# A change to a kernel

A Trainium2 kernel in raw Bass. Each change is traced through the code before it is run; then its result is given, and at the end why.

## The inputs

The reference program's inputs, by name, type and shape:

~~~text
x: float32 [32, 128, 128]
ctx_1024: float32 [32, 128, 128]
mask_1_bf0: bool [1]
mask_BxS2_fk0: float32 [32, 128]
L0_xattn_Wq: float32 [128, 128]
L0_xattn_Wk: float32 [128, 128]
L0_xattn_Wv: float32 [128, 128]
L0_xattn_Wo: float32 [128, 128]
L0_ffn_g1: float32 [128]
L0_ffn_be1: float32 [128]
L0_ffn_mix_w: float32 [128, 128]
L0_ffn_mix_b: float32 [128]
L0_ffn_g2: float32 [128]
L0_ffn_be2: float32 [128]
L0_ffn_router_w: float32 [128, 8]
L0_ffn_w1: float32 [8, 128, 512]
L0_ffn_b1: float32 [8, 512]
L0_ffn_w2: float32 [8, 512, 128]
L0_ffn_b2: float32 [8, 128]
L1_xattn_Wq: float32 [128, 128]
L1_xattn_Wk: float32 [128, 128]
L1_xattn_Wv: float32 [128, 128]
L1_xattn_Wo: float32 [128, 128]
L1_ffn_w1: float32 [512, 128]
L1_ffn_b1: float32 [512]
L1_ffn_w2: float32 [128, 512]
L1_ffn_b2: float32 [128]
L2_xattn_Wq: float32 [128, 128]
L2_xattn_bq: float32 [128]
L2_xattn_Wk: float32 [8, 128]
L2_xattn_bk: float32 [8]
L2_xattn_Wv: float32 [8, 128]
L2_xattn_bv: float32 [8]
L2_xattn_Wo: float32 [128, 128]
L2_xattn_bo: float32 [128]
L2_ffn_m1: float32 [128, 64]
L2_ffn_m2: float32 [64, 8, 64]
L2_ffn_mb: float32 [8, 64]
L2_ffn_w1: float32 [128, 8, 64]
L2_ffn_w2: float32 [64, 8, 128]
L2_ffn_b2: float32 [128]
L3_xattn_w_input: float32 [1, 128]
L3_xattn_dot_scale: float32 [128]
L3_ffn_Wg: float32 [8, 128]
L3_ffn_W1: float32 [8, 128, 512]
L3_ffn_W2: float32 [8, 256, 128]
~~~

## The kernel

This version passes the check below. Parts that the changes do not touch are left out, as marked.

~~~python
import concourse.bass as bass
from concourse import mybir
from contextlib import ExitStack
F32 = mybir.dt.float32
F32R = mybir.dt.float32r
BF16 = mybir.dt.bfloat16
F16 = mybir.dt.float16
FP8 = mybir.dt.float8e4
U32 = mybir.dt.uint32
ALU = mybir.AluOpType
ACT = mybir.ActivationFunctionType
AX = mybir.AxisListType
NB = 32
S = 128
D = 128
TOK = NB * S
GB = 4
GT = GB * S
HALF = GT // 2
NG = NB // GB
# ... lines 21 to 26 left out
LN_EPS = 1e-5
START = 1
CAPACITY = TOK * 2 * 5 // 4 // 8
class Steps:
    def __init__(self, eng, sem):
        self.eng, self.sem, self.base, self.n = eng, sem, 0, 0
    def start(self, base):
        self.base, self.n = base, 0
    def did(self, ins):
        ins.then_inc(self.sem, 1)
        self.n += 1
    def wait(self):
        self.eng.wait_ge(self.sem, self.base + self.n)
    def link(self, ins):
        self.did(ins)
        self.wait()
class Core:
    pass
def end_stage(nc, sems):
    nc.clear_and_free_semaphores(sems)
    nc.all_engine_barrier()
def multi_head_attention(nc, core, name, wq, wk, wv, wo, rope=False, shared_kv=None,
                         load_rest=None, experts=None):
    kd = DH if shared_kv else D
    kheads = 1 if shared_kv else NH
    if rope:
        K1, K2, X, Q1, Q2, V = range(6)
        PLACE = {V: 0, K1: 1, K2: 2, X: 3, Q1: 4, Q2: 5}
# ... lines 55 to 63 stand in the diff
    dve_steps = 2 * (GB * 4 + GB + (2 if rope else 0) + (GB if shared_kv else 0))
    CREDIT = 2
    ctx = ExitStack()
    with ctx:
        def sb(what, shape, dt):
            return ctx.enter_context(nc.sbuf_tensor(f"{name}_{what}", shape, dt))
        def pb(what, dt=F32):
            return ctx.enter_context(nc.psum_tensor(f"{name}_{what}", [128, 2048 // mybir.dt.size(dt)], dt))
        sems = []
        def sem(what):
            sems.append(nc.alloc_semaphore(name=f"{name}_{what}"))
            return sems[-1]
        q_stack = [sb(f"q_stack{i}", [WITH_MAX, NH, HALF], BF16) for i in range(4)]
        k_stack = [sb(f"k_stack{i}", [WITH_MAX, kheads, HALF], BF16) for i in range(4)]
        ctxT = [sb(f"ctxT{i}", [D, GT], F32) for i in range(2)]
        v_pad = [sb(f"v_pad{i}", [S, GB, kheads, VW], F32) for i in range(2)]
        probsT = [sb(f"probsT{i}", [S, NH, S], F32) for i in range(2)]
        k_f = sb("k_f", [kd, GT], F32)
        q_f = sb("q_f", [D, GT], F32)
        raw = [sb(f"raw{i}", [D, 1, 512], F32) for i in range(2)] if experts else None
        rot_f = sb("rot_f", [D, GT], F32) if rope else None
        k_parts = sb("k_parts", [kd, 3, GT], BF16)
        q_parts = sb("q_parts", [D, 3, GT], BF16)
        split_r = sb("split_r", [D, GT], F32)
        stats = sb("stats", [S, GB, 6], F32)
        mv = sb("mv", [S, GB, 2], F32)
        rstd = sb("rstd", [S, GB], F32)
        xn = sb("xn", [S, GB, D], F32)
# ... lines 92 to 111 left out
        mt_copied = sem("mt_copied")
        max_loaded = [sem(f"max_loaded{i}") for i in range(2)]
# ... lines 114 to 123 left out
        x_added = sem("x_added")
# ... lines 125 to 143 left out
        PIECES = 16
        def loop_of(eng):
            return eng.Fori(0, NG // 2)
        block = ctx.enter_context(nc.Block())
        @block.sync
        def _(sp):
            def load_ctx(g, p, at):
                if not (isinstance(g, int) and g < 2):
                    sp.wait_ge(prep_ready, U * (g - 1))
                sp.dma_start(ctxT[p][:, :], core.ctxT_dram[:, bass.ds(at * GT, GT)]).then_inc(ctx_loaded[p], 16)
            def store(g, p, parts, dram, split, written, again):
                sp.wait_ge(split, g + 1)
                for half in range(2):
                    to = dram[p][half].rearrange("i r t -> r i t")
                    now = parts[:, :, half * HALF:(half + 1) * HALF]
                    sp.dma_start(to[:, 0:3, :], now).then_inc(written, 16)
                    if again:
                        sp.dma_start(to[:, 3:5, :], now[:, 0:2, :]).then_inc(written, 16)
            def stack_half(g, p, half):
                slot = 2 * p + half
                if not (isinstance(g, int) and g < 2):
                    sp.wait_ge(pv_done, CREDIT + GB * g - 6 + 2 * half)
                for dest, dram, heads, step, written in ((k_stack[slot], core.k_scratch[kd], kheads, 0, kw_done),
                                                         (q_stack[slot], core.q_scratch, NH, 1, qw_done)):
                    core.settle(sp)
                    sp.wait_ge(written, 32 * (1 + step) * (g + 1))
                    rows = dram[p][half].rearrange("i (d h) t -> (i d) (h t)", h=heads)
                    span = rows.shape[1]
                    three = bass.AP(tensor=rows.tensor, offset=rows.offset,
                                    ap=[[span, 3 * DH], [step * DH * span, 3], [1, span]])
                    if isinstance(g, int) and g == 0 and half == 0 and step == 0:
                        sp.wait_ge(ones_done, 4)
                    sp.dma_start(dest[0:COMBO, :, :].rearrange("r h t -> r (h t)"), three)\
                        .then_inc(stack_loaded[slot], 16)
            def fetch(e, p):
                if experts:
                    if not isinstance(e, int):
                        sp.wait_ge(raw_split, e - 1)
                    sp.dma_start(raw[p][:, :, :], experts[0][:, bass.ds(e, 1), :]).then_inc(raw_loaded[p], 16)
            def prep(g, p, nxt):
# ... lines 184 to 190 stand in the diff
            prep(1, 1, 2)
            if load_rest:
                load_rest(sp)
            fetch(0, 0)
            fetch(1, 1)
            with sp.Fori(0, NG // 2 - 1) as it:
                for gg in range(2):
                    g = it * 2 + gg + 2
                    prep(g, gg, core.wrapped(it * 2 + gg + 3))
                    fetch(g, gg)
            prep(NG, 0, 1)
            sp.wait_ge(ctx_loaded[1], 16 * (NG // 2 + 1))
        def split_rest(eng, own, src, parts, rows, g, use, lead, done):
            eng.wait_ge(lead, g + 1)
            eng.wait_ge(prep_free, U * g + use + 1)
            core.settle(eng)
            own.link(eng.tensor_tensor(split_r[0:rows, :], src[:, :], parts[:, 0, :], ALU.subtract))
            core.settle(eng)
            own.link(eng.tensor_copy(parts[:, 1, :], split_r[0:rows, :]))
            core.settle(eng)
            eng.tensor_tensor(parts[:, 2, :], split_r[0:rows, :], parts[:, 1, :], ALU.subtract).then_inc(done, 1)
            eng.wait_ge(done, g + 1)
            core.settle(eng)
        def values(eng, g, p):
            eng.wait_ge(prep_ready, U * g + V + 1)
            if isinstance(g, int) and g == 0:
                eng.wait_ge(fill_done, 2)
            else:
# ... lines 219 to 221 left out
            dst = v_pad[p][:, :, :, 0:DH]
            if shared_kv:
                ins = eng.tensor_tensor(dst[:, :, 0, :], src[:, :, 0, :],
                                        shared_kv[2][:, None, :].to_broadcast([S, GB, DH]), ALU.add)
            else:
                ins = eng.copy(dst, src)
            ins.then_inc(prep_free, 1)
        def may_overwrite(eng, g, split, written, copies):
            if not (isinstance(g, int) and g == 0):
                eng.wait_ge(split, g)
                eng.wait_ge(written, 32 * copies * g)
                core.settle(eng)
        @block.gpsimd
        def _(pool):
            own = Steps(pool, pool_own)
            for n, t in enumerate(k_stack):
                pool.memset(t[64:WITH_MAX, :, :], 1.0).then_inc(ones_done, 1)
                pool.wait_ge(ones_done, n + 1)
            for t in v_pad:
                own.did(pool.memset(t[:, :, :, :], 0.0))
            own.wait()
            for t in v_pad:
                pool.memset(t[:, :, :, DH:DH + 1], 1.0).then_inc(fill_done, 1)
            def inverse_deviation(g):
                pool.wait_ge(stats_done, g + 1)
                core.settle(pool)
                own.link(pool.tensor_scalar(rstd[:, :], mv[:, :, 1], LN_EPS, None, ALU.add))
                pool.tensor_tensor(rstd[:, :], rstd[:, :], core.minus_half[:, 0:GB], ALU.pow)\
# ... lines 250 to 255 stand in the diff
            split_rest(pool, own, q_f, q_parts, D, 1, QL, q_lead, q_split)
            first = own.n
            steps = 1 + 2 * 2 + (experts is not None)
# ... lines 259 to 267 stand in the diff
                        pool.wait_ge(raw_loaded[gg], 16 * (it + 1))
                        core.settle(pool)
                        own.link(pool.tensor_copy(lead, raw[gg][:, :, :]))
                        core.settle(pool)
                        pool.tensor_tensor(rest, raw[gg][:, :, :], lead.bitcast(F32), ALU.subtract)\
                            .then_inc(raw_split, 1)
                    assert own.n == steps
        @block.scalar
        def _(act):
            scale = float(DH) ** -0.5
            def take_x(g):
                act.wait_ge(prep_ready, U * g + X + 1)
                if not (isinstance(g, int) and g == 0):
                    act.wait_ge(prep_ready, U * (g - 1) + QL + 1)
                act.copy(xnT[:, :], prep_bank[:, :]).then_inc(prep_free, 1)
            def copy_max(b, q):
                act.wait_ge(mt_ready, b + 1)
                act.copy(max_partsT[q % 2][:, :], wo_bank16[0:96, 0:S]).then_inc(mt_copied, 1)
                act.wait_ge(mt_copied, b + 1)
                at = (q % 2) * S
                act.dma_start(q_stack[q // 2 % 4][COMBO:WITH_MAX, :, at:at + S],
                              max_partsT[q % 2][0:3 * NH, :])\
                    .then_inc(max_loaded[q % 2], 16)
            def exps(b, n, c):
                act.wait_ge(st_ready, 4 * b + c + 1)
                if c == 0:
                    act.wait_ge(pv_done, b + CREDIT - 1)
                act.activation(probsT[n % 2][:, c * HQ:(c + 1) * HQ, :], st_bank[c % 2][:, :].rearrange(
# ... lines 296 to 299 left out
                act.copy(out_nT[:, :], t_bank[:, 0:S]).then_inc(ot1_copied, 1)
            def copy_outT(b):
                act.wait_ge(pv_done, b + CREDIT)
                act.wait_ge(t4_ready, START + b)
                act.copy(outT[:, :, :].rearrange("p a q -> p (a q)"), pv_bank[:, :]).then_inc(ot_copied, 1)
            def take_projection(g, use, dst, parts, rows, bias, split, written, copies, lead):
                act.wait_ge(prep_ready, U * g + use + 1)
                core.settle(act)
                may_overwrite(act, g, split, written, copies)
                for to, done in ((dst[:, :], lead), (parts[:, 0, :], prep_free)):
                    if shared_kv:
                        ins = act.activation(to, prep_bank[0:rows, :], ACT.Identity, bias=bias)
                    else:
                        ins = act.copy(to, prep_bank[0:rows, :])
                    ins.then_inc(done, 1)
            def take(use, g, p):
                if use == X:
                    take_x(g)
                elif use == V and not shared_kv:
                    values(act, g, p)
                elif not rope and use == K1:
                    take_projection(g, K1, k_f, k_parts, kd, shared_kv and shared_kv[1], k_split, kw_done, 1, k_lead)
                elif not rope and use == Q1:
                    take_projection(g, Q1, q_f, q_parts, D, shared_kv and shared_kv[0], q_split, qw_done, 2, q_lead)
            act.sem_inc(exp_done, CREDIT)
            act.sem_inc(ot1_copied, START)
            for g in range(2):
# ... lines 327 to 350 stand in the diff
            own.did(dve.memset(max_parts[:, :], 0.0))
            dve.sem_inc(x_added, START)
            dve.memset(pv_bank[:, :], 1.0).then_inc(pv_done, CREDIT)
            own.wait()
            def statistics(at):
                for j in range(GB):
                    own.did(dve.bn_stats(stats[:, j, :], core.x_tile(at * GB + j)))
                own.wait()
                core.settle(dve)
                for j in range(GB):
                    last = dve.bn_aggr(mv[:, j, :], stats[:, j, :])
                last.then_inc(stats_done, 1)
            def normalise(g, at):
                dve.wait_ge(rstd_done, g + 1)
                dve.wait_ge(stats_done, g + 1)
                if not (isinstance(g, int) and g == 0):
                    dve.wait_ge(prep_ready, U * (g - 1) + X + 1)
                for j in range(GB):
                    last = dve.tensor_scalar(xn[:, j, :], core.x_tile(at * GB + j), mv[:, j, 0:1],
                                             rstd[:, j:j + 1], ALU.subtract, ALU.mult)
                last.then_inc(xn_done, 1)
            def rotate(g, use, dst, parts, split, written, copies, lead):
                first = use in (K1, Q1)
                table, into = (core.rope_cos, dst) if first else (core.rope_sin, rot_f)
                dve.wait_ge(prep_ready, U * g + use + 1)
                if first:
                    may_overwrite(dve, g, split, written, copies)
# ... lines 378 to 385 left out
            def prep(use, g, p):
                if use == V and shared_kv:
                    values(dve, g, p)
                elif rope and use in (K1, K2):
                    rotate(g, use, k_f, k_parts, k_split, kw_done, 1, k_lead)
                elif rope and use in (Q1, Q2):
                    rotate(g, use, q_f, q_parts, q_split, qw_done, 2, q_lead)
            def row_max(b, c):
                dve.wait_ge(s_ready, 4 * b + c + 1)
                dve.tensor_reduce(neg_max[:, c * HQ:(c + 1) * HQ], s_bank[c % 2][:, :].rearrange(
                    "q (a k) -> q a k", a=HQ), AX.X, ALU.max, negate=True).then_inc(max_done, 1)
            def split_max(b):
                dve.wait_ge(max_done, 4 * (b + 1))
                if not (isinstance(b, int) and b == 0):
                    dve.wait_ge(mt_ready, b)
                own.link(dve.tensor_copy(max_parts[:, 0:NH], neg_max[:, :]))
                own.link(dve.tensor_tensor(max_r[:, :], neg_max[:, :], max_parts[:, 0:NH], ALU.subtract))
                own.link(dve.tensor_copy(max_parts[:, NH:2 * NH], max_r[:, :]))
                dve.tensor_tensor(max_parts[:, 2 * NH:3 * NH], max_r[:, :], max_parts[:, NH:2 * NH],
                                  ALU.subtract).then_inc(m_split, 1)
                dve.wait_ge(m_split, b + 1)
            def divide(b):
                dve.wait_ge(t4_ready, START + b + 1)
                dve.wait_ge(t1_ready, START + b)
                out = t_bank[:, :].rearrange("q (c a v) -> q c a v", a=HQ, c=4)
                sums = rsum[:, :].rearrange("q (c a) -> q c a", c=4)
                own.link(dve.reciprocal(sums, out[:, :, :, DH]))
                dve.tensor_tensor(out_n[:, :].rearrange("q (c a d) -> q c a d", c=4, a=HQ), out[:, :, :, 0:DH],
                                  sums[:, :, :, None].to_broadcast([S, 4, HQ, DH]), ALU.mult).then_inc(o_norm, 1)
            def add_bias(b):
                if shared_kv:
                    own.did(dve.tensor_tensor(core.x_tile(b - 1), core.x_tile(b - 1), shared_kv[3], ALU.add))
            def add_x(b):
                if shared_kv:
                    own.wait()
                dve.wait_ge(wo_ready, START + b + 1)
                dve.tensor_tensor(core.x_tile(b - 1), core.x_tile(b - 1), wo_bank[:, 0:D], ALU.add)\
                    .then_inc(x_added, 1)
            for g in range(2):
                statistics(g)
                normalise(g, g)
                for use in range(U - g):
                    prep(use, g, g)
                    if use == KL and g == 0:
# ... lines 430 to 436 stand in the diff
            head = own.n
            with loop_of(dve) as it:
# ... lines 439 to 463 stand in the diff
            add_bias(NB)
            add_x(NB)
        @block.tensor
        def _(pe):
            def scores(b, n, c):
                slot, at = n // 2 % 4, (n % 2) * S
                if c == 0 and n % 2 == 0:
                    rounds = 1 + n // (2 * GB) + (0 if isinstance(b, int) else scores.it)
                    pe.wait_ge(stack_loaded[slot], STACKED * rounds)
                if not (isinstance(b, int) and b == 0 and c < 2):
                    pe.wait_ge(max_done, 4 * b + c - 1)
                for a in range(HQ):
                    h = c * HQ + a
                    last = pe.matmul(s_bank[c % 2][:, a * S:(a + 1) * S], q_stack[slot][0:COMBO, h, at:at + S],
                                     k_stack[slot][0:COMBO, h % kheads, at:at + S], start=True, stop=True)
                last.then_inc(s_ready, 1)
            def scoresT(b, n, c):
                pe.wait_ge(exp_done, 4 * b + c - 1 + CREDIT)
                if c == 0:
                    pe.wait_ge(max_loaded[n % 2], PIECES * (4 * scores.it + n // 2 + 1))
                slot, at = n // 2 % 4, (n % 2) * S
                for a in range(HQ):
                    h = c * HQ + a
                    last = pe.matmul(st_bank[c % 2][:, a * S:(a + 1) * S], k_stack[slot][:, h % kheads, at:at + S],
                                     q_stack[slot][:, h, at:at + S], start=True, stop=True)
                last.then_inc(st_ready, 1)
            def probs_v(b, n, c):
                pe.wait_ge(exp_done, 4 * b + c + 1 + CREDIT)
                if c == 0:
                    pe.wait_ge(ot_copied, b + 1)
                p = n // GB % 2
                for a in range(HQ):
                    h = c * HQ + a
                    last = pe.matmul(pv_bank[a * VW:(a + 1) * VW, c * S:(c + 1) * S],
                                     v_pad[p][:, n % GB, h % kheads, :], probsT[n % 2][:, h, :], start=True, stop=True)
                if c == 3:
# ... lines 500 to 507 stand in the diff
                pe.wait_ge(ot1_copied, START + b)
                for a in range(HQ):
                    last = pe.transpose(t_bank[:, a * S:(a + 1) * S], outT[:, a, :], core.ident[:, :])
                last.then_inc(t4_ready, 1)
            def transpose_out(b):
                pe.wait_ge(o_norm, b + 1)
                pe.transpose(t_bank[:, 0:S], out_n[:, :], core.ident[:, :]).then_inc(t1_ready, 1)
            def project_out(b):
                pe.wait_ge(ot1_copied, START + b + 1)
# ... lines 517 to 523 stand in the diff
                    pe.wait_ge(prep_free, U * g + use)
                if use == K1:
                    pe.wait_ge(ctx_loaded[p], 16 * rounds)
                if use in (K1, K2) and use is not None:
                    w = wk[0] if use == K1 else wk[1]
                    ins = pe.matmul(prep_bank[0:kd, :], w, ctxT[p][:, :], start=True, stop=True)
                elif use == X:
                    pe.wait_ge(xn_done, g + 1)
                    for j in range(GB):
                        ins = pe.transpose(prep_bank[:, j * S:(j + 1) * S], xn[:, j, :], core.ident[:, :])
                elif use == V:
                    for j in range(GB):
                        ins = pe.matmul(prep_bank[:, j * D:(j + 1) * D], ctxT[p][:, j * S:(j + 1) * S], wv,
                                        start=True, stop=True)
                else:
                    w = wq[0] if use == Q1 else wq[1]
                    ins = pe.matmul(prep_bank[:, :], w, xnT[:, :], start=True, stop=True)
                ins.then_inc(prep_ready, 1)
            for started in (t4_ready, t1_ready, wo_ready):
                pe.sem_inc(started, START)
            for g in range(2):
                for use in range(U - g):
                    prep(g, g, 1, use)
            for c in range(4):
                scores(0, 0, c)
# ... lines 549 to 580 stand in the diff
    end_stage(nc, sems)
class Norm:
    def __init__(self, core, sb, sem, own, per_group=1):
        self.core, self.own, self.per = core, own, per_group
        self.stats = sb("stats", [S, GB, 6], F32)
        self.mv = sb("mv", [S, GB, 2], F32)
        self.rstd = sb("rstd", [S, GB], F32)
        self.stats_done = sem("stats_done")
        self.rstd_done = sem("rstd_done")
    def statistics(self, dve, tiles):
        for j in range(GB):
            self.own.did(dve.bn_stats(self.stats[:, j, :], tiles[j]))
        self.own.wait()
        self.core.settle(dve)
        for j in range(GB):
            last = dve.bn_aggr(self.mv[:, j, :], self.stats[:, j, :])
        last.then_inc(self.stats_done, 1)
    def inverse_root(self, pool, own, k):
        pool.wait_ge(self.stats_done, k + 1)
        self.core.settle(pool)
        own.link(pool.tensor_scalar(self.rstd[:, :], self.mv[:, :, 1], LN_EPS, None, ALU.add))
        pool.tensor_tensor(self.rstd[:, :], self.rstd[:, :], self.core.minus_half[:, 0:GB], ALU.pow)\
            .then_inc(self.rstd_done, 1)
    def apply(self, dve, k, tiles, outs):
        dve.wait_ge(self.rstd_done, k + 1)
        dve.wait_ge(self.stats_done, k + 1)
        for j in range(GB):
            last = dve.tensor_scalar(outs[j], tiles[j], self.mv[:, j, 0:1], self.rstd[:, j:j + 1],
# ... lines 609 to 620 left out
def first(g):
    return isinstance(g, int) and g == 0
def quantised_ffn(nc, core, name, w1T, b1, wq, bq):
    FC = 4
    ctx = ExitStack()
    with ctx:
# ... lines 627 to 639 left out
        x_added = sem("x_added")
# ... lines 641 to 646 left out
        def _(pool):
# ... lines 648 to 650 left out
            with pool.Fori(0, NG) as g:
# ... lines 652 to 654 left out
        def _(dve):
            own_d.eng = dve
            dve.sem_inc(x_added, START)
            def front(g, at):
                tiles = [core.x_tile(at * GB + j) for j in range(GB)]
                norm.statistics(dve, tiles)
# ... lines 661 to 665 left out
            with dve.Fori(0, NG) as g:
# ... lines 667 to 672 left out
                dve.tensor_tensor(x4, x4, y16[:, :, :].rearrange("t b d -> t (b d)"), ALU.add)\
                    .then_inc(x_added, 1)
                assert own_d.n == PER
        @block.scalar
        def _(act):
            def copy_xT(g, p):
                act.wait_ge(t_ready, g + 1)
                if not (isinstance(g, int) and g < 2):
# ... lines 681 to 683 left out
            with act.Fori(0, NG // 2) as it:
# ... lines 685 to 697 left out
        def _(pe):
# ... lines 699 to 709 left out
            with pe.Fori(0, NG // 2) as it:
                for p in range(2):
# ... lines 712 to 720 left out
                    pe.wait_ge(x_added, START + g)
# ... lines 722 to 728 left out
def chosen_unit_ffn(nc, core, name, m1, m2b, w1, w2, b2, to_clear):
# ... lines 730 to 734 left out
    with ctx:
# ... lines 736 to 766 left out
        x_added = sem("x_added")
# ... lines 768 to 782 left out
        def _(pool):
# ... lines 784 to 791 left out
            with pool.Fori(0, NG) as g:
# ... lines 793 to 798 left out
        def _(dve):
# ... lines 800 to 802 left out
            def statistics(at):
                norm.statistics(dve, [core.x_tile(at * GB + j) for j in range(GB)])
            def normalise(g, at):
                if not first(g):
                    dve.wait_ge(t_ready, g)
                norm.apply(dve, g, [core.x_tile(at * GB + j) for j in range(GB)],
                           [xn[:, j, :] for j in range(GB)]).then_inc(xn_done, 1)
            def mark(b, q):
# ... lines 811 to 813 left out
                dve.tensor_reduce(top[q][:, :], blocks(l_bank[q]), AX.X, ALU.max).then_inc(top_red, 1)
# ... lines 815 to 823 left out
            def add_x(b):
                dve.wait_ge(y_ready, CREDIT + b)
                dve.tensor_tensor(core.x_tile(b - 1), core.x_tile(b - 1), y_bank[:, 0:D], ALU.add).then_inc(x_added, 1)
            for g in range(2):
                statistics(g)
                normalise(g, g)
            mark(0, 0)
            head = own_d.n
            with dve.Fori(0, NG) as g:
                own_d.start(head + GB * g)
                for n in range(GB):
# ... lines 835 to 840 left out
                    if n == 2:
                        statistics(core.wrapped(g + 2))
                    if n == 3:
                        normalise(g + 2, core.wrapped(g + 2))
            add_x(NB)
        @block.scalar
        def _(act):
            def copy_xT(g, p):
                act.wait_ge(t_ready, g + 1)
                if not (isinstance(g, int) and g < 2):
                    act.wait_ge(m_ready, GB * (g - 1))
                act.copy(xnT[p][:, :], t_bank[:, :]).then_inc(t_copied, 1)
            def copy_lr(g, p):
                act.wait_ge(lr_ready, g + 1)
                if not (isinstance(g, int) and g < 2):
# ... lines 856 to 871 left out
            with act.Fori(0, NG // 2) as it:
# ... lines 873 to 881 left out
        def _(pe):
# ... lines 883 to 892 left out
            def logits(b, n, g):
# ... lines 894 to 896 left out
                if not (isinstance(b, int) and b < 2):
# ... lines 898 to 920 left out
            def result(b, q):
                pe.wait_ge(h_done, START + b + 1)
                pe.wait_ge(x_added, b + 1)
# ... lines 924 to 937 left out
            with pe.Fori(0, NG // 2) as it:
# ... lines 939 to 950 left out
def one_head_attention(nc, core, name, w_in, dot_scale):
    ctx = ExitStack()
    with ctx:
# ... lines 954 to 960 left out
        loaded = [sem(f"loaded{i}") for i in range(2)]
# ... lines 962 to 980 left out
        x_added = sem("x_added")
# ... lines 982 to 986 left out
        def _(sp):
            def load(p, at):
                sp.dma_start(ctxT[p][:, :], core.ctxT_dram[:, bass.ds(at * GT, GT)]).then_inc(loaded[p], 16)
                sp.dma_start(mask[p][:, :], core.mask_dram[bass.ds(at, 1), :].to_broadcast([S, GT])).then_inc(loaded[p], 16)
# ... lines 991 to 996 left out
            with sp.Fori(0, NG // 2 - 1) as it:
# ... lines 998 to 1002 left out
            sp.wait_ge(att_done, NG - 1)
            load(0, 0)
        @block.gpsimd
        def _(pool):
# ... lines 1007 to 1009 left out
            with pool.Fori(0, NG) as g:
# ... lines 1011 to 1013 left out
        def _(dve):
            own_d.eng = dve
            dve.sem_inc(x_added, START)
            def statistics(at):
                norm.statistics(dve, [core.x_tile(at * GB + j) for j in range(GB)])
            def normalise(g, at):
                if not first(g):
                    dve.wait_ge(t_ready, g)
                norm.apply(dve, g, [core.x_tile(at * GB + j) for j in range(GB)],
                           [xn[:, j, :] for j in range(GB)]).then_inc(xn_done, 1)
            def masked(g, p, rounds):
                dve.wait_ge(loaded[p], 32 * rounds)
                dve.wait_ge(a_ready, g + 1)
                if not (isinstance(g, int) and g < 2):
# ... lines 1028 to 1031 left out
                dve.tensor_reduce(neg_max[p][:, :], att[p][:, :, :], AX.X, ALU.max, negate=True).then_inc(max_done, 1)
            for g in range(2):
                statistics(g)
                normalise(g, g)
            masked(0, 0, 1)
            statistics(2)
            normalise(2, 2)
            head = own_d.n
            with dve.Fori(0, NG // 2) as it:
                for p in range(2):
# ... lines 1042 to 1044 left out
                    statistics(core.wrapped(g + 3))
                    dve.wait_ge(exp_done, GB * (g + 2))
                    own_d.link(dve.reciprocal(rsum[:, :], sums[p][:, :]))
                    normalise(g + 3, core.wrapped(g + 3))
# ... lines 1049 to 1052 left out
                    last.then_inc(x_added, 1)
        @block.scalar
        def _(act):
# ... lines 1056 to 1062 left out
            def exps(g, p):
                act.wait_ge(max_done, g + 1)
                if not (isinstance(g, int) and g < 2):
                    act.wait_ge(p_ready, START + g - 1)
                    act.wait_ge(x_added, START + g - 1)
# ... lines 1068 to 1075 left out
            with act.Fori(0, NG // 2) as it:
# ... lines 1077 to 1084 left out
        def _(pe):
# ... lines 1086 to 1092 left out
            def logits(g, p, rounds):
                pe.wait_ge(loaded[p], 32 * rounds)
# ... lines 1095 to 1103 left out
            def output(g, p, it):
# ... lines 1105 to 1112 left out
                pe.wait_ge(x_added, START + g)
# ... lines 1114 to 1122 left out
            with pe.Fori(0, NG // 2) as it:
# ... lines 1124 to 1128 left out
def expert_ffn(nc, core, name, w1_lead, w1_rest, w2_dram, b1, router_w, dense=None, capacity=None):
# ... lines 1130 to 1134 left out
    with ctx:
# ... lines 1136 to 1157 left out
        if capacity:
            chosen16 = sb("chosen16", [S, GB, NE], BF16)
            place = sb("place", [S, GB, NE])
            counts = sb("counts", [S, GB, NE])
            before = sb("before", [S, GB + 1, NE])
# ... lines 1163 to 1207 left out
        def _(pool):
# ... lines 1209 to 1217 left out
            with pool.Fori(0, NG // 2) as it:
                for gg in range(2):
                    g = it * 2 + gg
# ... lines 1221 to 1223 left out
                    split_r(g + 1, 1 - gg)
        @block.vector
        def _(dve):
# ... lines 1227 to 1230 left out
            def step_n(g, at, p):
                tiles = [core.x_tile(at * GB + j) for j in range(GB)]
                norm.statistics(dve, tiles)
                own.did(norm.apply(dve, g * LN, tiles, rows(xh)))
                own.wait()
                norm.statistics(dve, rows(xh))
# ... lines 1237 to 1241 left out
            def step_mix(g, at, p):
# ... lines 1243 to 1250 left out
                norm.statistics(dve, rows(x1))
            def step_r(g, at, p):
# ... lines 1253 to 1256 left out
                else:
                    tiles = [core.x_tile(at * GB + j) for j in range(GB)]
                    norm.statistics(dve, tiles)
# ... lines 1260 to 1278 left out
            def step_logits(g, at, p):
                dve.wait_ge(l_ready, g + 1)
                logits = r_bank[:, 0:GB * NE].rearrange("t (b e) -> t b e", b=GB)
                if dense:
                    own.link(dve.tensor_reduce(lmax[:, :], logits, AX.X, ALU.max))
# ... lines 1284 to 1288 left out
            def step_gates(g, at, p):
                dve.wait_ge(e_done, g + 1)
                if dense:
                    own.link(dve.tensor_reduce(psum_[:, :], pr[:, :, :], AX.X, ALU.add))
# ... lines 1293 to 1296 left out
                    if not (isinstance(g, int) and g < 2):
# ... lines 1298 to 1311 left out
            def step_capacity(g, at, p):
# ... lines 1313 to 1321 left out
                own.link(dve.tensor_tensor(place[:, :, :], both[:, 0, :, :], before[:, 0:GB, :], ALU.add))
                if not (isinstance(g, int) and g < 2):
                    dve.wait_ge(y_added, CREDIT + NE * (g - 1))
                dve.scalar_tensor_tensor(gates[p][:, :, :], place[:, :, :], float(capacity), pr[:, :, :],
# ... lines 1326 to 1346 left out
            def gate_values(i, e):
                if not (isinstance(i, int) and i < 2):
# ... lines 1349 to 1361 left out
            with dve.Fori(0, NG // 2) as it:
                own.start(head + it * core.moe_steps(dense) * 2)
                for gg in range(2):
                    g = it * 2 + gg
                    for e in range(NE):
                        if capacity:
                            gate_values(g * NE + e + 1, gg * NE + e + 1)
                        if dense and e == 0:
                            step_b2(g, g, gg)
                        for s in D_STEPS.get(e, []):
                            steps[s](g + 1, g + 1, 1 - gg)
                        add_expert(g, e, gg)
                assert own.n == core.moe_steps(dense) * 2, (own.n, head)
        @block.scalar
        def _(act):
# ... lines 1377 to 1379 left out
            def step_r(g, p):
                act.wait_ge(r_ready, g + 1)
                if not (isinstance(g, int) and g < 2):
# ... lines 1383 to 1396 left out
            def activate(i, e):
                for f in range(FC):
                    act.wait_ge(h_ready, START + HC * i + f + 1)
                    if dense:
                        if f == 0 and not (isinstance(i, int) and i < 2):
# ... lines 1402 to 1413 left out
            with act.Fori(0, NG // 2) as it:
                for gg in range(2):
                    g = it * 2 + gg
                    for e in range(NE):
                        activate(g * NE + e + 1, gg * NE + e + 1)
                        for s in A_STEPS.get(e, []):
                            steps[s](g + 1, 1 - gg)
        @block.tensor
        def _(pe):
# ... lines 1423 to 1501 left out
            with pe.Fori(0, NG // 2) as it:
                for gg in range(2):
                    g = it * 2 + gg
                    for e in range(NE):
                        hidden.group = g + (e + 1) // NE
                        hidden(g * NE + e + 1, gg * NE + e + 1, (gg + (e + 1) // NE) % 2)
                        if dense and e == 0:
                            step_b2(g, gg)
                        result(g, e)
                        for s in T_STEPS.get(e, []):
                            steps[s](g + 1, 1 - gg)
    end_stage(nc, sem.all)
def capacity_ffn(nc, core, name, w1_lead, w1_rest, w2_dram, router_w, capacity, slots_in, slots_out, out):
    NE, FC = 8, w2_dram.shape[2]
    RT = 8
    NR = NB // RT
# ... lines 1518 to 1525 left out
    with ctx:
        sb, pb, sem = names(nc, ctx, name)
        w2 = sb("w2", [128, NE, FC, D])
        stats = sb("stats", [S, NB, 6])
        mv = sb("mv", [S, NB, 2])
        rstd = sb("rstd", [S, NB])
        xn = sb("xn", [S, NB, D])
# ... lines 1533 to 1540 left out
        place = sb("place", [S, RT, NE])
# ... lines 1542 to 1546 left out
        index = sb("index", [S, 2, 2, NB], U32)
        diff = [sb(f"diff{i}", [S, RT]) for i in range(2)]
        share = sb("share", [S, 2, RT])
        gates = sb("gates", [S, 2, NB])
# ... lines 1551 to 1587 left out
        x_added = sem("x_added")
# ... lines 1589 to 1594 left out
        def _(sp):
# ... lines 1596 to 1603 left out
            sp.wait_ge(scattered, 16 * 2 * NB)
# ... lines 1605 to 1610 left out
            for g in range(NG):
                sp.wait_ge(x_added, GB * (g + 1))
                sp.dma_start(out_rows[:, g * GB:(g + 1) * GB, :],
                             core.x_group(g).rearrange("t (b d) -> t b d", b=GB)).then_inc(out_stored, 16)
            sp.wait_ge(out_stored, 16 * NG)
        @block.gpsimd
        def _(pool):
# ... lines 1618 to 1635 left out
            for b in range(NB):
                if b >= RING:
                    pool.wait_ge(x_added, b - RING + 1)
# ... lines 1639 to 1644 left out
        def _(dve):
# ... lines 1646 to 1648 left out
            def statistics(c):
                for b in range(c * RT, (c + 1) * RT):
                    own.did(dve.bn_stats(stats[:, b, :], core.x_tile(b)))
                own.wait()
                core.settle(dve)
                for b in range(c * RT, (c + 1) * RT):
                    last = dve.bn_aggr(mv[:, b, :], stats[:, b, :])
                last.then_inc(stats_done, 1)
            def normalise(c):
                dve.wait_ge(rstd_done, c + 1)
                for b in range(c * RT, (c + 1) * RT):
                    last = dve.tensor_scalar(xn[:, b, :], core.x_tile(b), mv[:, b, 0:1], rstd[:, b:b + 1],
                                             ALU.subtract, ALU.mult)
                    if b % GB == GB - 1:
                        last.then_inc(xn_done, 1)
            def choose(c):
# ... lines 1665 to 1667 left out
                for k, left in enumerate((logits, rest_l[:, :, :])):
                    own.link(dve.tensor_reduce(top[:, k, :], left, AX.X, ALU.max))
# ... lines 1670 to 1672 left out
                    own.link(dve.tensor_reduce(best[:, k, :], mark[:, :, :], AX.X, ALU.min))
# ... lines 1674 to 1681 left out
            def locate(c):
# ... lines 1683 to 1685 left out
                own.did(dve.tensor_tensor(place[:, :, :], earlier[:, 0:RT, :],
# ... lines 1687 to 1690 left out
                own.link(dve.tensor_tensor(placed[:, :, :, :], pick[c % 2][:, :, :, :],
                                           place[:, None, :, :].to_broadcast([S, 2, RT, NE]), ALU.mult))
                own.link(dve.tensor_reduce(slot[:, :, :], placed[:, :, :, :], AX.X, ALU.add))
# ... lines 1694 to 1710 left out
            statistics(0)
            statistics(1)
            normalise(0)
            normalise(1)
            choose(0)
            statistics(2)
            statistics(3)
            locate(0)
            normalise(2)
            choose(1)
            locate(1)
            normalise(3)
# ... lines 1723 to 1744 left out
            for b in range(NB):
                dve.wait_ge(gathered[b % RING], 32 * (b // RING + 1))
                for k in range(2):
# ... lines 1748 to 1751 left out
                    else:
                        ins.then_inc(x_added, 1)
        @block.scalar
        def _(act):
# ... lines 1756 to 1767 left out
            for c in range(NR):
                exponent(c)
                if 2 * c + 5 < NG:
# ... lines 1771 to 1799 left out
        def _(pe):
# ... lines 1801 to 1807 left out
            def logits(g):
                c, half = g // 2, g % 2
# ... lines 1810 to 1812 left out
                for j in range(GB):
                    at = (half * GB + j) * NE
# ... lines 1815 to 1835 left out
            def turn_slots(u):
# ... lines 1837 to 1839 left out
                else:
                    pe.wait_ge(t_copied, NG)
# ... lines 1842 to 1879 left out
def program(nc, ap, out, stages=range(8)):
    core = Core()
    ctx = ExitStack()
    with ctx:
# ... lines 1884 to 1887 left out
        x_sb = sb("x_sb", [S, (1 + NB + GB) * D])
        x_all = x_sb[:, D:(1 + NB) * D].rearrange("t (b d) -> t b d", d=D)
        core.x_tile = lambda b: x_sb[:, bass.ds((b + 1) * D, D)]
        core.wrapped = lambda g: g % NG
        core.x_group = lambda g: x_sb[:, bass.ds(g * GT + D, GT)]
        core.moe_steps = lambda dense: 37 if dense else 31
        settled = ctx.enter_context(nc.semaphore("settled"))
        core.settle = lambda eng: eng.sem_inc(settled, 1)
        core.ctxT_dram, core.ctx_dram, core.mask_dram = ap["ctxT"], ap["ctx"], ap["mask"]
        core.q_scratch = [dram(f"q_scratch{i}", (2, 5, D, HALF), BF16) for i in range(2)]
        core.k_scratch = {n: [dram(f"k_scratch{n}_{i}", (2, 3, n, HALF), BF16) for i in range(2)] for n in (D, DH)}
        slots_in, slots_out = (dram(what, (8 * CAPACITY, D), F32) for what in ("slots_in", "slots_out"))
        core.ident = sb("ident", [128, 128])
        core.ident16 = sb("ident16", [128, 128], BF16)
        core.rope_cos = sb("rope_cos", [D, S])
        core.rope_sin = sb("rope_sin", [D, S])
        core.minus_half = sb("minus_half", [128, 2 * GB])
        core.ones_row = sb("ones_row", [1, S])
        core.iota8 = sb("iota8", [S, 8])
        core.earlier = sb("earlier", [S, S], BF16)
        wide_earlier = sb("wide_earlier", [S, S])
        core.ones16 = sb("ones16", [S, S], BF16)
        core.first_tie = sb("first_tie", [128, 128], BF16)
# ... lines 1911 to 1957 left out
        with nc.Block() as block:
# ... lines 1959 to 1967 left out
            def _(pool):
                pool.memset(x_sb[:, 0:D], 0.0)
                pool.memset(x_sb[:, (1 + NB) * D:], 0.0)
# ... lines 1971 to 2011 left out
def shape_constants():
# ... lines 2013 to 2018 left out
    half = 4
# ... lines 2020 to 2023 left out
    c["rope_cos"] = np.ascontiguousarray(cos[:, d % half].T).astype(np.float32)
    c["rope_sin"] = np.ascontiguousarray((sin[:, d % half] * np.where(d < half, -1.0, 1.0)).T).astype(np.float32)
# ... lines 2026 to 2084 left out
~~~

## The check

Each version is built for the chip and then run in the instruction-level simulator with its race detector on. The run must end, and the outputs must be finite and agree with the reference within bounds. A version can fail by a data race, a semaphore race, a deadlock, NaN or inf, wrong values, a read of memory that it has not written, or a refusal by the build. The simulator fills memory that was never written with NaN and refuses most reads of bytes that still belong to an earlier tile.

## Change 1, to the kernel above

~~~diff
--- before.py
+++ after.py
@@ -55,9 +55,10 @@
     else:
         K1, X, Q1, V = range(4)
         K2 = Q2 = None
-        PLACE = {V: 0, K1: 1, X: 3, Q1: 4}
+        PLACE = {V: 0, K1: 1, X: 2, Q1: 3}
     U = V + 1
-    STATISTICS, NORMALISE = 0, 2
+    PLACES = 3
+    STATISTICS, NORMALISE = 9, 11
     def uses_at(place, g):
         return [(use, g + (1 if use == V else 2)) for use, at in PLACE.items() if at == place]
     QL, KL = (Q2, K2) if rope else (Q1, K1)
@@ -184,7 +185,7 @@
                 load_ctx(g + 1, 1 - p, nxt)
                 store(g, p, k_parts, core.k_scratch[kd], k_split, kw_done, False)
                 store(g, p, q_parts, core.q_scratch, q_split, qw_done, True)
-                for half in range(1 if isinstance(g, int) and g == NG else 2):
+                for half in range(2):
                     stack_half(g, p, half)
             load_ctx(0, 0, 0)
             prep(0, 0, 1)
@@ -250,6 +251,7 @@
                     .then_inc(rstd_done, 1)
             inverse_deviation(0)
             inverse_deviation(1)
+            inverse_deviation(2)
             pool.wait_ge(q_split, 1)
             core.settle(pool)
             split_rest(pool, own, k_f, k_parts, kd, 1, KL, k_lead, k_split)
@@ -259,9 +261,9 @@
             with loop_of(pool) as it:
                 for gg in range(2):
                     own.start(first + (it * 2 + gg) * steps)
-                    inverse_deviation(it * 2 + gg + 2)
                     split_rest(pool, own, k_f, k_parts, kd, it * 2 + gg + 2, KL, k_lead, k_split)
                     split_rest(pool, own, q_f, q_parts, D, it * 2 + gg + 2, QL, q_lead, q_split)
+                    inverse_deviation(it * 2 + gg + 3)
                     if experts:
                         e = it * 2 + gg
                         lead, rest = (t[:, bass.ds(e, 1), :] for t in experts[1:])
@@ -327,24 +329,27 @@
                 for use in range(U - g):
                     take(use, g, g)
             copy_max(0, 0)
+            copy_max(1, 1)
             with loop_of(act) as it:
                 for n in range(2 * GB):
                     b = it * (2 * GB) + n
                     def place(j):
-                        for use, g in uses_at(2 * (n % GB) + j, it * 2 + n // GB):
+                        for use, g in uses_at(PLACES * (n % GB) + j, it * 2 + n // GB):
                             take(use, g, (n // GB + (1 if use == V else 2)) % 2)
                     copy_outT(b)
                     exps(b, n, 0)
-                    copy_max(b + 1, n + 1)
                     exps(b, n, 1)
+                    copy_max(b + 2, n + 2)
                     place(0)
                     exps(b, n, 2)
                     copy_out(b)
                     exps(b, n, 3)
                     place(1)
+                    place(2)
             copy_outT(NB)
             copy_out(NB)
-            act.wait_ge(max_loaded[0], PIECES * (NB // 2 + 1))
+            for loaded in max_loaded:
+                act.wait_ge(loaded, PIECES * (NB // 2 + 1))
         @block.vector
         def _(dve):
             own = Steps(dve, dve_own)
@@ -430,7 +435,9 @@
                         split_rest(dve, own, k_f, k_parts, kd, g, KL, k_lead, k_split)
                     if use == QL and g == 0:
                         split_rest(dve, own, q_f, q_parts, D, g, QL, q_lead, q_split)
-            for b in range(2):
+            statistics(2)
+            normalise(2, 2)
+            for b in range(3):
                 for c in range(4):
                     row_max(b, c)
                 split_max(b)
@@ -439,25 +446,26 @@
                 own.start(head + it * dve_steps)
                 for n in range(2 * GB):
                     b = it * (2 * GB) + n
-                    ahead = it * 2 + n // GB + 2
+                    ahead = it * 2 + n // GB + 3
                     def place(j):
-                        at = 2 * (n % GB) + j
+                        at = PLACES * (n % GB) + j
                         if at == STATISTICS:
                             statistics(core.wrapped(ahead))
                         if at == NORMALISE:
                             normalise(ahead, core.wrapped(ahead))
                         for use, g in uses_at(at, it * 2 + n // GB):
                             prep(use, g, (n // GB + (1 if use == V else 2)) % 2)
-                    row_max(b + 2, 0)
-                    row_max(b + 2, 1)
+                    row_max(b + 3, 0)
+                    row_max(b + 3, 1)
                     divide(b)
                     add_bias(b)
                     place(0)
-                    row_max(b + 2, 2)
-                    row_max(b + 2, 3)
+                    row_max(b + 3, 2)
+                    row_max(b + 3, 3)
                     add_x(b)
-                    split_max(b + 2)
+                    split_max(b + 3)
                     place(1)
+                    place(2)
             assert own.n == dve_steps, own.n
             own.start(head + dve_steps * (NG // 2))
             divide(NB)
@@ -500,8 +508,11 @@
                     last.then_inc(pv_done, 1)
             def transpose_max(b):
                 pe.wait_ge(m_split, b + 1)
-                if not (isinstance(b, int) and b == 0):
-                    pe.wait_ge(x_added, START + b - 1)
+                if not isinstance(b, int):
+                    pe.wait_ge(mt_copied, b)
+                    pe.wait_ge(x_added, START + b - 2)
+                elif b == 1:
+                    pe.wait_ge(mt_copied, 1)
                 pe.transpose(wo_bank16[0:96, 0:S], max_parts[:, :], core.ident16[:, :]).then_inc(mt_ready, 1)
             def transpose_outT(b):
                 pe.wait_ge(ot_copied, b + 1)
@@ -517,7 +528,7 @@
                 if isinstance(b, int) and b == NB:
                     pe.wait_ge(x_added, START + b)
                 else:
-                    pe.wait_ge(mt_copied, b + 2)
+                    pe.wait_ge(mt_copied, b + 3)
                 pe.matmul(wo_bank[:, 0:D], out_nT[:, :], wo, start=True, stop=True).then_inc(wo_ready, 1)
             def prep(g, p, rounds, use):
                 if not (isinstance(g, int) and U * g + use == 0):
@@ -549,32 +560,36 @@
             for c in range(4):
                 scores(1, 1, c)
             transpose_max(0)
+            for c in range(4):
+                scores(2, 2, c)
+            transpose_max(1)
             with loop_of(pe) as it:
                 for n in range(2 * GB):
                     b = it * (2 * GB) + n
                     scores.it = it
                     def place(j):
-                        for use, g in uses_at(2 * (n % GB) + j, it * 2 + n // GB):
+                        for use, g in uses_at(PLACES * (n % GB) + j, it * 2 + n // GB):
                             ahead = n // GB + (1 if use == V else 2)
                             prep(g, ahead % 2, it + 1 + ahead // 2, use)
                     scoresT(b, n, 0)
-                    scores(b + 2, n + 2, 0)
-                    transpose_max(b + 1)
+                    scores(b + 3, n + 3, 0)
+                    transpose_max(b + 2)
                     scoresT(b, n, 1)
                     transpose_outT(b)
-                    scores(b + 2, n + 2, 1)
+                    scores(b + 3, n + 3, 1)
                     place(0)
                     scoresT(b, n, 2)
-                    scores(b + 2, n + 2, 2)
+                    scores(b + 3, n + 3, 2)
                     probs_v(b, n, 0)
                     probs_v(b, n, 1)
                     transpose_out(b)
                     scoresT(b, n, 3)
-                    scores(b + 2, n + 2, 3)
+                    scores(b + 3, n + 3, 3)
                     place(1)
                     project_out(b)
                     probs_v(b, n, 2)
                     probs_v(b, n, 3)
+                    place(2)
             transpose_outT(NB)
             transpose_out(NB)
             project_out(NB)
~~~

### Trace

1. The hunks in order.
 - Places: non-rope X 3→2 and Q1 4→3. There are three places per batch, STATISTICS at 9, NORMALISE at 11.
 - sync: `stack_half` also loads half 1 for g = NG (slot 1, `stack_loaded[1]`).
 - pool: `inverse_deviation(2)` is added up front. In the loop it becomes g+3 and follows the splits (`rstd`, `mv`, `stats_done`).
 - act: `copy_max(1, 1)` is added up front. In the loop it is b+2, after `exps(b, n, 1)`. Both `max_loaded` semaphores are waited for at the end.
 - DVE: `statistics(2)`, `normalise(2, 2)` and a third row_max/split_max come before the loop. The loop runs b+3 and groups +3.
 - PE: new waits in `transpose_max`, `mt_copied, b + 3` in `project_out`, and `scores(2)` and `transpose_max(1)` up front. The loop has scores b+3, transpose_max b+2 and `place(2)`.

2. Place order. Uses must go through `prep_bank` in the order U*g+use. Non-rope gives V(G+1), K1, X, Q1 of G+2 at 0, 1, 2, 3. Rope gives V, K1, K2, X, Q1, Q2 at 0 to 5. Batch n%4 = 0 covers 0 to 2 and n%4 = 1 covers 3 to 5. Both orders match the numbering, and all three engines call place(0), (1), (2) in that order.

3. Do the normalised rows exist in time? X(G+2) waits `xn_done, g + 1`, here G+3. For G=0 that needs `normalise(2)`, now up front; for G=1, normalise(3) at place 11 of G=0. normalise(G+3) waits `prep_ready, U * (g - 1) + X + 1`, which is X(G+2), issued at place 2 or 3 of the same G. The single `xn` is therefore read before it is rewritten.

4. Can pool's early `inverse_deviation(2)` block? It waits `stats_done` 3, which follows DVE's two group preps. Group 1 on DVE needs `k_split` and `q_split` at 1, and DVE makes those itself for g == 0. Nothing printed there needs pool's split of group 1. `fill_done` precedes it on pool. `rstd` is rewritten only after statistics(2), queued behind normalise(1) on the FIFO DVE, whose later own.wait and dependency waits intervene. No cycle appears.

5. Pool in the loop: the splits of G+2 need leads from places up to 5. Then inverse(G+3) needs statistics(G+3) at place 9, and DVE asks for `rstd_done` at place 11. The last is G=7: statistics(10) makes `stats_done` 11, and inverse index 7+3 = 10 waits for 11. wrapped(10) = 2, so the x tiles are in range. Experts follow in the same pool iteration; fetch(g) wants `raw_split` g-1, made in pool iteration g-2. That closes without a cycle. Step counts per iteration stay the same, so both asserts hold.

6. Stack slots. scores(b+3, n+3) at n=5 is index 8, slot 0, rounds 2+it. At the end it=3, n=7 gives batch 34, index 10, slot 1, rounds 1+1+3 = 5. `stack_loaded[1]` gets groups 0, 2, 4, 6, and 8 only through the changed `range(2)`: 5 rounds. Group 8 half 1 waits `pv_done` CREDIT+32-6+2 = CREDIT+28, so batches 26 and 27, the former owners, are finished.

7. Can the earlier need for group g deadlock? scores(4g) is now at b = 4g-3, in G=g-1, n=1. Half 0 of group g needs pv through batch 4g-7 and the splits from G=g-2. Half 1, needed at b = 4g-1, requires batch 4g-5. All lie in earlier iterations. The sync load before them waits for V(g-1), at place 0 of G=g-2.

8. DRAM scratch: store(g) overwrites what the stacks of g-2 read. PE waits for group g-2 half 1 before scores(4g-6), at b = 4g-9 (for g=2 in the preamble). K1(g) is made at b = 4g-8, and its split gates the store. The read is finished first.

9. The score banks. scores(b+3,c) waits `max_done` 4(b+3)+c-1, which is row_max two calls back. In the preamble scores(2,0) needs 7 and scores(2,2) needs 9. The latter needs DVE past split_max(1), which waits `mt_ready` 1 from transpose_max(0), issued earlier. split_max(2) waits `mt_ready` 2; transpose_max(1) needs `m_split` 2 and `mt_copied` 1, both reachable.

10. Is `wo_bank16` safe if it shares wo_bank's bank? The allocation is left out, so sharing is assumed. transpose_max(b+2) waits `mt_copied` b+2, meaning copy_max(b+1) has finished reading, and `x_added` START+b, meaning add_x(b-1) has. project_out(b) waits `mt_copied` b+3, meaning copy_max(b+2) has read. At b=0: 2, START and 3. At b=31: 33, START+31 and 34. The last project_out waits START+32. No PE write meets an ACT or DVE read, which the Trainium skill's PSUM page would count as a collision.

11. Could two copies on one `max_loaded` semaphore mix? The Trainium skill's DMA page warns that transfers in flight on one semaphore can fill each other's count. scoresT(b,0) waits 16*(b//2+1). The next transfer of that parity is copy_max(b+2), after `exps(b, n, 1)`, which waits st_ready 4b+2. PE had passed its wait for b by then, so the full count of b had landed. The same chain shows `max_partsT[b%2]` is no longer being read. copy_max(0) and copy_max(1) use different buffers and semaphores.

12. The destination of copy_max(b+2) is q_stack slot (n+2)//2%4, rows from COMBO up. Its former reader, scoresT(b-6), is finished. The stack DMAs write rows 0:COMBO, disjoint. Final counts: q = 0,2..32 and 1,3..33, 17 each, equal to `NB // 2 + 1`.

13. One iteration for a cycle. PE: transpose_max(b+2) needs split_max(b+2), copy_max(b+1) and add_x(b-1), all from iteration b-1. Act's copy_max(b+2) needs that transpose, issued before scoresT(b,1). project_out(b) needs copy_out(b) and copy_max(b+2). DVE's add_x(b) needs project_out(b), and its place(1) follows. PE's place(1) needs the use freed at place(0), which DVE reaches before add_x. PE's place(2) needs the use freed at place(1), which DVE reaches after add_x(b) and split_max(b+3), with mt_ready b+3 already given. Act's place(1) follows exps(b,3), whose scoresT is already issued. No engine waits on its own future.

14. Overwrites. act or DVE K1(G+2) waits for the split and store of G+1, made by pool in iteration G-1 and by sync before any wait on G. `take_x` waits for QL of G+1, finished in G-1. V keeps place 0, so its left-out v_pad wait meets the same progress.

15. Weighing. Every shifted counter agrees at b=0, at group turns and at b=31. The riskiest new access is copy_max running two batches ahead into `max_partsT` and the shared `max_loaded` parity. The line `act.wait_ge(st_ready, 4 * b + c + 1)` in exps, ahead of it, closes it. The forecast is a pass; the left-out lines are the remaining doubt.

Verdict before the run: it passes the check (chance of passing: 88 in 100).

### Result

The version passed the check. It also gave the right result on a Trainium2 chip.

## Why change 1 passed

A near version failed with a data race:

~~~text
PsumBankConflict: PSUM bank conflict (core 0): PE WRITE(A0_wo_bank) and the earlier Activation READ(A0_wo_bank) both use PSUM bank 6, partitions 0-31, and nothing orders them: the earlier instruction is Activation instruction #14 and engine PE is only synchronized with Activation instructions through #12.
Prior Instruction I-547 : ACT TensorCopy wait:S[A0_mt_ready]>=2 out=[dt.bfloat16@A0_max_partsT1_set:[[128, 96], [1, 128]]] in=[dt.bfloat16@A0_wo_bank_set:[[1024, 96], [1, 128]]]  update:S[A0_mt_copied]++1
[cut]
~~~

From that version to this one:

~~~diff
--- before.py
+++ after.py
@@ -510,4 +510,5 @@
                 pe.wait_ge(m_split, b + 1)
                 if not isinstance(b, int):
+                    pe.wait_ge(mt_copied, b)
                     pe.wait_ge(x_added, START + b - 2)
                 elif b == 1:
~~~

The easiest place to break is the `wo_bank` bank, which PE's max transpose rewrites after Activation has read the previous one. In the loop's first batch `transpose_max(b + 2)` is `transpose_max(2)`, and copy_max(1) may still be reading. `pe.wait_ge(mt_copied, b)` with b = 2 demands both earlier copies.

No other wait there covers copy_max(1). `m_split` 3 comes from DVE, whose `mt_ready` wait leads back to PE. `x_added` START is the initial credit. In scoresT(0, 0, 0) `exp_done` 1 lies within CREDIT, and `max_loaded[0]` 16 covers only copy_max(0). On every later batch project_out(b-1) has already waited for `mt_copied` b+2, so the deciding case is the first.

The near version lacks exactly this line. Its message names the Activation read waiting for `S[A0_mt_ready]>=2`, which is copy_max(1), against a PE write of bank 6. The PE write's index is not printed, but it is likely transpose_max(2). The kernel before the change transposed only one batch ahead, so the `max_loaded[0]` wait protected its first batch and project_out the later ones.

The rule is in the message and on the PSUM page: two engines on one bank and quadrant must be ordered.

The trace in hindsight. The forecast was right. Step 10 decided it: `mt_copied` b+2 for transpose_max(b+2), giving 2 at b=0 and 33 at b=31, recounts correctly. It did not say that only the first batch depends on this wait, and step 15 ranked the `max_loaded` parity as riskier. Step 10 assumed that `wo_bank16` shares wo_bank's bank, with the allocation left out. The near message confirms this, since the copy's input is `A0_wo_bank_set`. Step 14 leaned on the left-out wait in `values`; the pass settles that doubt for the simulated run.

To carry over. When a producer moves one batch further ahead into a shared PSUM bank, check the first loop trip separately: a wait that ordered the old distance, here `max_loaded[0]` or the preceding project_out, may not cover the extra preamble copy.
